# A change to a kernel

A Trainium2 kernel in raw Bass. Each change is traced through the code before it is run; then its result is given, and at the end why.

## The inputs

From the reference program:

~~~python
kernel_name = 'mk_recurrent_d2_jaxref_r8_8caf19'
~~~

The reference program's inputs, by name, type and shape:

~~~text
L0_attn_x: float32 [16, 256, 128]
L0_attn_W_w: float32 [384, 128]
L0_attn_W_b: float32 [384]
L0_attn_proj_w: float32 [128, 128]
L0_attn_proj_b: float32 [128]
L0_attn_ln_g: float32 [128]
L0_attn_ln_b: float32 [128]
L0_attn_rpb: float32 [511, 16]
L0_ffn_gate_W: float32 [128, 8]
L0_ffn_gate_b: float32 [8]
L0_ffn_W1: float32 [8, 128, 512]
L0_ffn_b1: float32 [8, 512]
L0_ffn_W2: float32 [8, 512, 128]
L0_ffn_b2: float32 [8, 128]
L1_attn_W_Q: float32 [128, 128]
L1_attn_W_K: float32 [128, 128]
L1_attn_W_V: float32 [128, 128]
L1_ffn_Wr: float32 [128, 8]
L1_ffn_rb: float32 [8]
L1_ffn_W1: float32 [8, 128, 256]
L1_ffn_W2: float32 [8, 256, 128]
L1_ffn_W3: float32 [8, 128, 256]
L1_ffn_Ws1: float32 [128, 256]
L1_ffn_Ws2: float32 [256, 128]
L1_ffn_Ws3: float32 [128, 256]
~~~

## The kernel

This version passes the check below. Parts that the changes do not touch are left out, as marked.

~~~python
from contextlib import ExitStack
import numpy as np
import concourse.bass as bass
from concourse import mybir
F32 = mybir.dt.float32
BF16 = mybir.dt.bfloat16
I32 = mybir.dt.int32
ALU = mybir.AluOpType
ACT = mybir.ActivationFunctionType
X = mybir.AxisListType.X
P = 128
B, S = 16, 256
NT = B * S // P
GT = 4
NG = NT // GT
H, HD = 16, 8
E = 8
F0 = 512
F1 = 256
SLOTS = 256
SHARED = B * S // SLOTS
ROUTED0 = (B * S + E * (SLOTS - 1)) // SLOTS
ROUTED1 = (2 * B * S + E * (SLOTS - 1)) // SLOTS
# ... lines 24 to 26 left out
XROW = P + 16
WCOLS1 = 6 * P
FIRST = 13
TOPS = 4
OF_DVE1 = tuple(range(6, B))
GATES = (0, 3, 1, 4, 2, 5, 6, 7)
LN_EPS = 1e-5
BIG = 1e30
# ... lines 35 to 41 stand in the diff
class Sems:
    before = None
    def __init__(self, nc, _):
        self.nc, self.stack, self.all = nc, ExitStack(), []
        self.old, Sems.before = Sems.before, self
    def __call__(self, name):
        self.all.append(self.stack.enter_context(self.nc.semaphore(name)))
        return self.all[-1]
# ... lines 50 to 57 left out
class Bias:
    def __init__(self, nc, ctx):
        self.q = ctx.enter_context(nc.sbuf_tensor("bias_q", [P, H, S], F32))
def build_constants(nc, R, D, bias):
    with ExitStack() as ctx:
# ... lines 63 to 66 left out
        bias_in, stats_ok, mv_ok = sem("c_bias_in"), sem("c_stats_ok"), sem("c_mv_ok")
        eps_ok, rstd_ok = sem("c_eps_ok"), sem("c_rstd_ok")
# ... lines 69 to 72 left out
        loads = [(R.gate_w[0][:], D["gate_W"]), (R.gate_w[1][:], D["Wr"]),
                 (R.gb[:], bass.AP(tensor=D["gate_b"].tensor, offset=0, ap=[[0, P], [1, E]])),
                 (R.rb[:], bass.AP(tensor=D["rb"].tensor, offset=0, ap=[[0, P], [1, E]])),
                 (R.w_qkv[:], D["w_qkv"]), (R.b_qk[:], D["b_qk"]),
                 (R.b_v[:], D["b_v"]), (R.w_proj[:], D["w_proj"]),
                 (R.b_proj[:], bass.AP(tensor=D["b_proj"].tensor, offset=0, ap=[[0, P], [1, P]])),
                 (R.ln_g[:], bass.AP(tensor=D["ln_g"].tensor, offset=0, ap=[[0, P], [1, P]])),
                 (R.ln_b[:], bass.AP(tensor=D["ln_b"].tensor, offset=0, ap=[[0, P], [1, P]])),
                 (R.w_x1[:], D["w_x1"])]
        @block.sync
        def _(sp):
# ... lines 84 to 87 left out
            sp.dma_start(bias.q[:], D["rpb_rows"]).then_inc(bias_in, 16)
# ... lines 89 to 91 left out
        def _(pool):
            pool.memset(R.blank[:], 0.0).then_inc(flags, 1)
            pool.memset(R.xn[:, :, P:XROW], 0.0).then_inc(flags, 1)
# ... lines 95 to 117 left out
        def _(dve):
            dve.memset(R.zero32[:], 0.0)
            dve.wait_ge(x_in, 16)
            with dve.Fori(0, NG) as g:
                for k in range(GT):
                    dve.bn_stats(stats[:, bass.ds(GT * g + k, 1), :], R.x[:, GT * g + k, :]).then_inc(stats_ok, 1)
            dve.wait_ge(stats_ok, NT)
            for t in range(NT):
                dve.bn_aggr(R.mean_var[:, t, :], stats[:, t, :]).then_inc(mv_ok, 1)
            dve.wait_ge(loaded, 16 * len(loads))
            dve.tensor_copy(bv_wide[:], R.b_v[:].to_broadcast([P, P])).then_inc(bv_wide_ok, 1)
# ... lines 129 to 134 left out
def wait_if(eng, sem, value):
    if not isinstance(value, int) or value > 0:
        eng.wait_ge(sem, value)
# ... lines 138 to 141 left out
def row_rstd(pool, R, mv_ok, eps_ok, rstd_ok):
    pool.wait_ge(mv_ok, NT)
    pool.tensor_tensor(R.var_eps[:], R.mean_var[:, :, 1], R.eps[:].to_broadcast([P, NT]), ALU.add).then_inc(eps_ok, 1)
    pool.wait_ge(eps_ok, 1)
    pool.tensor_tensor(R.rstd[:], R.var_eps[:], R.neg_half[:].to_broadcast([P, NT]), ALU.pow).then_inc(rstd_ok, 1)
def layer_norm_gate(nc, R, D, bias):
    tag = "n0_"
    with ExitStack() as ctx:
        sem = Sems(nc, ctx)
        ctx.callback(sem.done)
        def sb(name, shape, dt=F32):
            return ctx.enter_context(nc.sbuf_tensor(tag + name, shape, dt))
        xn = [sb(f"xn{u}", [P, GT, P]) for u in range(2)]
        xt = [sb(f"xt{u}", [P, GT * P]) for u in range(2)]
# ... lines 156 to 158 left out
        turned, xt_ok = sem.pair(tag + "turned"), sem.pair(tag + "xt_ok")
# ... lines 160 to 164 left out
        def _(sp):
            sem.clear_old(sp)
            def pair(sp, j):
                for u in range(2):
# ... lines 169 to 172 left out
                    sp.dma_start(R.xt[:, bass.ds(GT * P * g, GT * P)], xt[u][:]).then_inc(xt_kept[u], 16)
# ... lines 174 to 178 left out
        def _(dve):
            def centre(dve, j):
                for u in range(2):
                    wait_if(dve, turned[u], j)
                    wait_if(dve, xn_kept[u], 16 * j)
                    for k in range(GT):
                        t = GT * (2 * j + u) + k
                        dve.tensor_scalar(xn[u][:, k, :], R.x[:, t, :], R.mean_var[:, t, 0:1],
                                          R.rstd[:, bass.ds(t, 1)], ALU.subtract, ALU.mult).then_inc(xn_ok[u], 1)
# ... lines 188 to 212 left out
        def _(pe):
            def turn(pe, j):
                for u in range(2):
# ... lines 216 to 219 left out
                    mm.then_inc(turned[u], 1)
# ... lines 221 to 233 left out
        def _(act):
            def pair(act, j):
                for u in range(2):
                    wait_if(act, turned[u], j + 1)
                    wait_if(act, gated[u], j)
                    wait_if(act, xt_kept[u], 16 * j)
                    act.activation(xt[u][:], pt[u][:], ACT.Copy).then_inc(xt_ok[u], 1)
            pairs_of_groups(act, pair)
def route(nc, R, D, layer, f):
# ... lines 243 to 245 left out
    with ExitStack() as ctx:
        sem = Sems(nc, ctx)
        ctx.callback(sem.done)
        def sb(name, shape, dt=F32):
            return ctx.enter_context(nc.sbuf_tensor(tag + name, shape, dt))
# ... lines 251 to 258 left out
        tiles, last, start = sb("tiles", [P, E]), sb("last", [P, E]), sb("start", [P, E])
        before = sb("before", [P, ROUTED1, E])
# ... lines 261 to 265 left out
        zeroed = sem(tag + "zeroed")
        if layer == 1:
# ... lines 268 to 272 left out
            down_ok, y_ok = sem(tag + "down_ok"), sem(tag + "y_ok")
# ... lines 274 to 325 left out
        def _(sp):
            sem.clear_old(sp)
            if layer == 0:
                sp.wait_ge(zeroed, blank_slots(sp, R, D["slots0"], ROUTED0, zeroed))
        @block.gpsimd
        def _(pool):
# ... lines 332 to 336 left out
            else:
                for i in range(SHARED0):
# ... lines 339 to 341 left out
                    pool.tensor_tensor(hid[u][:], lin[u][:], pre[u][:], ALU.mult).then_inc(hid_ok, 1)
        @block.scalar
        def _(act):
            def read_up(i):
# ... lines 346 to 349 left out
                act.activation(lin[u][:], ph[u][0][:], ACT.Copy).then_inc(read_ok, 1)
            def read_y(i):
                act.wait_ge(down_ok, i + 1)
                act.activation(f.shared[:, 2 * i:2 * i + 2, :], py[i % 2][:, 0:2 * P].rearrange("p (k d) -> p k d", k=2),
                               ACT.Copy).then_inc(y_ok, 1)
# ... lines 355 to 361 left out
        def _(pe):
# ... lines 363 to 369 left out
            def down(i):
                u = i % 2
                wait_if(pe, y_ok, i - 1)
                pe.wait_ge(hid_ok, i + 1)
                for k in range(2):
                    for c in range(2):
                        at = c * SLOTS + k * P
# ... lines 377 to 394 left out
def blank_slots(eng, R, slots, tiles, done):
    n = 4
    for i in range(0, tiles, n):
        m = (min(i + n, tiles) - i) * SLOTS // P
        eng.dma_start(slots[i * SLOTS:i * SLOTS + m * P, 0:P].rearrange("(n p) d -> p n d", p=P),
                      R.blank[:].unsqueeze(1).to_broadcast([P, m, P])).then_inc(done, 16)
    return 16 * -(-tiles // n)
# ... lines 402 to 405 left out
def experts0(nc, R, D):
    tag = "e0_"
    tiles, ahead, C = ROUTED0, AHEAD[0], F0 // P
    with ExitStack() as ctx:
        sem = Sems(nc, ctx)
        ctx.callback(sem.done)
        def sb(name, shape, n=2, dt=F32):
            return [ctx.enter_context(nc.sbuf_tensor(f"{tag}{name}{u}", shape, dt)) for u in range(n)]
# ... lines 414 to 424 left out
        py = [ctx.enter_context(nc.psum_tensor(f"{tag}py{u}", [P, 512], F32)) for u in range(2)]
        in_ok = [sem(f"{tag}in_ok{r}") for r in range(ahead)]
        stored = [sem(f"{tag}stored{r}") for r in range(ahead)]
        turned, x_ok, up_ok, pre_ok = sem(tag + "turned"), sem(tag + "x_ok"), sem(tag + "up_ok"), sem(tag + "pre_ok")
        hid_ok, down_ok, y_ok = sem(tag + "hid_ok"), sem(tag + "down_ok"), sem(tag + "y_ok")
# ... lines 430 to 432 left out
        def over_tiles(eng, do, until=rounds, begin=0):
            at = begin
            if begin == 0:
                for r in range(ahead):
                    do(eng, 0, r)
                at = 1
# ... lines 439 to 449 left out
        def load(sp, j, r):
# ... lines 451 to 456 left out
            sp.dma_start(b_down[r][:], D["b2"][bass.ds(e, 1), :].to_broadcast([P, P])).then_inc(in_ok[r], 16)
        @block.sync
        def _(sp):
# ... lines 460 to 463 left out
            def tile(sp, j, r):
                i = ahead * j + r
                sp.wait_ge(y_ok, i + 1)
# ... lines 467 to 473 left out
        def turn(pe, j, r):
# ... lines 475 to 479 left out
            mm.then_inc(turned, 1)
# ... lines 481 to 490 left out
        def down(pe, j, r):
            i, u = ahead * j + r, r % 2
            wait_if(pe, y_ok, i - 1)
# ... lines 494 to 511 left out
        def x_copy(act, j, r):
            j, r, i = ring(j, r)
            act.wait_ge(turned, i + 1)
            wait_if(act, up_ok, 2 * (i - 1))
            act.activation(x_t[r % 2][:], pt[:, 0:SLOTS], ACT.Copy).then_inc(x_ok, 1)
# ... lines 517 to 535 left out
        def vector_up(dve, j, r):
# ... lines 537 to 539 left out
            for n in range(2):
                dve.wait_ge(up_ok, 2 * i + n + 1)
                wait_if(dve, hid_ok, 2 * (i - 1))
                dve.tensor_tensor(pre[u][:, 2 * n:2 * n + 2, :], ph[u][n][:],
                                  w[r][:, b_up + 2 * n:b_up + 2 * n + 2].unsqueeze(2).to_broadcast([P, 2, SLOTS]),
                                  ALU.add).then_inc(pre_ok, 1)
        def vector_down(dve, j, r):
# ... lines 547 to 550 left out
            dve.tensor_tensor(y_out[r][:], got, b_down[r][:].unsqueeze(1).to_broadcast([P, 2, P]), ALU.add
                              ).then_inc(y_ok, 1)
# ... lines 553 to 560 left out
def combine0(nc, R, D, f):
# ... lines 562 to 564 left out
    with ExitStack() as ctx:
# ... lines 566 to 568 left out
        def sb(name):
            return [ctx.enter_context(nc.sbuf_tensor(f"{tag}{name}{r}", [P, P], F32)) for r in range(ring)]
# ... lines 571 to 575 left out
        stats_ok, mv_ok = sem(tag + "stats_ok"), sem(tag + "mv_ok")
        eps_ok, rstd_ok = sem(tag + "eps_ok"), sem(tag + "rstd_ok")
        xn_ok, turned, xt_ok = sem(tag + "xn_ok"), sem(tag + "turned"), sem(tag + "xt_ok")
# ... lines 579 to 581 left out
        def _(pool):
            def inverse_std(o):
                tiles = slice(octet * o, octet * (o + 1))
                pool.wait_ge(mv_ok, octet * (o + 1))
                pool.tensor_tensor(R.var_eps[:, tiles], R.mean_var[:, tiles, 1], R.eps[:].to_broadcast([P, octet]),
                                   ALU.add).then_inc(eps_ok, 1)
                pool.wait_ge(eps_ok, o + 1)
                pool.tensor_tensor(R.rstd[:, tiles], R.var_eps[:, tiles], R.neg_half[:].to_broadcast([P, octet]),
                                   ALU.pow).then_inc(rstd_ok, 1)
# ... lines 591 to 608 left out
        def _(act):
            def copy_xt(g):
                act.wait_ge(turned, g + 1)
                act.activation(R.xt[:, GT * P * g:GT * P * (g + 1)], pt[g % 2][:], ACT.Copy).then_inc(xt_ok, 1)
# ... lines 613 to 625 left out
        def _(pe):
            def turn(g):
# ... lines 628 to 632 left out
                mm.then_inc(turned, 1)
            def router(g):
# ... lines 635 to 637 left out
                for k in range(GT):
                    t = GT * g + k
                    mm = pe.matmul(pg[g % 2][:, k * E:(k + 1) * E], R.xt[:, t * P:(t + 1) * P], R.gate_w[1][:],
# ... lines 641 to 648 left out
        def _(dve):
            def add(t):
# ... lines 651 to 654 left out
                dve.tensor_tensor(prod[r][:], R.s[:, t, :], gate[r][:], ALU.mult).then_inc(prod_ok, 1)
# ... lines 656 to 658 left out
                dve.tensor_tensor(R.x[:, t, :], R.x[:, t, :], prod[r][:], ALU.add).then_inc(x_ok, 1)
                if t:
                    aggregate(t - 1)
            def statistics(t):
                dve.wait_ge(x_ok, t + 1)
                dve.bn_stats(stats[:, t, :], R.x[:, t, :]).then_inc(stats_ok, 1)
            def aggregate(t):
                dve.wait_ge(stats_ok, t + 1)
                dve.bn_aggr(R.mean_var[:, t, :], stats[:, t, :]).then_inc(mv_ok, 1)
            def centre(t):
                dve.wait_ge(rstd_ok, t // octet + 1)
                dve.tensor_scalar(R.xn[:, t, 0:P], R.x[:, t, :], R.mean_var[:, t, 0:1], R.rstd[:, t:t + 1],
                                  ALU.subtract, ALU.mult).then_inc(xn_ok, 1)
            def logits(g):
                dve.wait_ge(gated, g + 1)
                dve.tensor_scalar(R.logits[:, GT * g:GT * (g + 1), :],
                                  pg[g % 2][:, 0:GT * E].rearrange("p (k e) -> p k e", e=E), SCALE1, None, ALU.mult
                                  ).then_inc(logits_ok, 1)
            for t in range(NT + behind):
                if t < NT:
                    add(t)
                if t == NT - 1:
                    statistics(t)
                    aggregate(t)
                if t >= behind:
                    centre(t - behind)
                    if (t - behind) % GT == GT - 1 and t - behind >= 2 * GT:
                        logits((t - behind) // GT - 2)
            logits(NG - 2)
# ... lines 688 to 695 stand in the diff
        def sb(name, shape, dt=F32):
            return ctx.enter_context(nc.sbuf_tensor(tag + name, shape, dt))
        def ps(name):
            return ctx.enter_context(nc.psum_tensor(tag + name, [P, 512], F32))
        part = [sb(f"part{u}", [P, PARTS, 2 * S], BF16) for u in range(2)]
        qst = [sb(f"qst{u}", [KROWS, H, S], BF16) for u in range(2)]
        kst = [sb(f"kst{u}", [KROWS, H, S], BF16) for u in range(2)]
        va = [sb(f"va{u}", [P, 2, 2, 2, QUAD, 32]) for u in range(2)]
        low = [sb(f"low{r}", [P, QUAD, P]) for r in range(args)]
        high = [sb(f"high{r}", [P, QUAD, S]) for r in range(args)]
        top = [sb(f"top{r}", [P, 2, QUAD]) for r in range(args)]
        prob = [[sb(f"prob{u}{x}", [P, S + P]) for x in range(QUAD)] for u in range(2)]
        o_raw, o_n, o_t = sb("o_raw", [P, 2, S]), sb("o_n", [P, 2, P]), sb("o_t", [P, S])
        rden = sb("rden", [P, 2 * H])
# ... lines 710 to 723 stand in the diff
        y = p_misc[:, S:2 * S].rearrange("p (t d) -> p t d", t=2)
        def at_parts(b, k, f):
            return ((b % 2 * 2 + k) * 2 + f) * PARTS * P // 2 * S
        def spill(sp, b):
            u = b % 2
            sp.wait_ge(s["part3"], b + 1)
            for f in range(2):
                wait_if(sp, stacked[u][f], 64 * (b // 2))
# ... lines 732 to 736 left out
        def stack(sp, b, f):
            u = b % 2
            wait_if(sp, s["scored"], H * (b - 2) + HALF * (f + 1))
            sp.wait_ge(spilled[u][f], 32 * (b // 2 + 1))
            heads = slice(HALF * f, HALF * (f + 1))
            src = bass.AP(tensor=D["parts"].tensor, offset=at_parts(b, 1, f),
                          ap=[[0, PARTS], [HALF * S, PARTS * HD], [1, HALF * S]])
            sp.dma_start(kst[u][:, heads, :], src).then_inc(stacked[u][f], 16)
            for i in range(PARTS):
                src = bass.AP(tensor=D["parts"].tensor, offset=at_parts(b, 0, f) + i * P // 2 * S,
# ... lines 747 to 752 stand in the diff
            for b in range(B):
# ... lines 754 to 775 stand in the diff
            b, h = m // quads, QUAD * (m % quads) + x
# ... lines 777 to 797 stand in the diff
            pe.transpose(bank[:, S:S + P], high[r][:, x, P:S], R.ident[:]).then_inc(s["turned"], 1)
# ... lines 799 to 806 stand in the diff
                    pe.wait_ge(s["ones_ok"], 4)
                wait_if(pe, s["o_raw_ok"], b)
            def early(x, start, stop):
                return pe.matmul(p_o[32 * x:32 * (x + 1), S * i2:S * (i2 + 1)], va[b % 2][:, 0, i1, i2, x, :],
                                 prob[m % 2][x][:, 0:S], start=start, stop=stop)
            def late(x):
                return pe.matmul(p_o[32 * x:32 * (x + 1), S * i2 + P:S * (i2 + 1)], va[b % 2][:, 1, i1, i2, x, :],
                                 prob[m % 2][x][:, S:S + P], start=False, stop=False)
            if i1 == 0:
                for x in range(QUAD):
                    early(x, True, False)
            for x in range(QUAD):
                mm = late(x)
            if i1 == 1:
                for x in range(QUAD):
                    mm = early(x, False, True)
# ... lines 823 to 829 stand in the diff
                    mm = pe.transpose(p_misc[:, at:at + P], o_raw[:, i2, q * P:(q + 1) * P], R.ident[:])
            mm.then_inc(s["o_turned"], 1)
        def turn_on(pe, b):
            pe.wait_ge(s["on_ok"], b + 1)
            for q in range(2):
                mm = pe.transpose(p_misc[:, q * P:(q + 1) * P], o_n[:, q, :], R.ident[:])
            mm.then_inc(s["on_turned"], 1)
        def project_o(pe, b):
            pe.wait_ge(s["o_t_ok"], b + 1)
            for q in range(2):
                mm = pe.matmul(p_misc[:, S + q * P:S + (q + 1) * P], o_t[:, q * P:(q + 1) * P], R.w_proj[:],
                               start=True, stop=True)
            mm.then_inc(s["projected"], 1)
        @block.tensor
        def _(pe):
            for b in range(3):
                project(pe, b)
                if b == 0:
                    values(pe, 0)
            for m in range(2):
                for x in range(QUAD):
                    score(pe, m, x)
            for n in range(last + 8):
                b, g = divmod(n, quads)
                for x in range(QUAD):
                    if n + 2 < last:
# ... lines 856 to 865 stand in the diff
                    turn_on(pe, b - 1)
                if g == 3 and 0 <= b - 1 < B:
                    project_o(pe, b - 1)
                if 1 <= n <= last:
                    weigh(pe, n - 1)
        def first_part(act, b):
            act.wait_ge(s["qk_mm"], b + 1)
            for f in range(2):
                wait_if(act, spilled[b % 2][f], 32 * (b // 2))
            for k in range(2):
                act.activation(part[b % 2][:, 0, k * S:(k + 1) * S], p_qk[:, k * S:(k + 1) * S], ACT.Identity,
                               bias=R.b_qk[:, k:k + 1]).then_inc(s["part1"], 1)
        def second_part(act, b):
            act.wait_ge(s["rest_ok"], 2 * (b + 1))
            act.activation(part[b % 2][:, 1, :], p_qk[:], ACT.Copy).then_inc(s["part2"], 1)
        def read_v(act, b):
            act.wait_ge(s["v_mm"], b + 1)
            wait_if(act, s["weighed"], quads * (b - 1))
            if b < 2:
                act.wait_ge(s["ones_ok"], 4)
            for k in range(2):
# ... lines 887 to 893 stand in the diff
            act.wait_ge(s["max_ok"], 2 * (QUAD * m + x + 1))
# ... lines 895 to 910 stand in the diff
            act.activation(o_raw[:].rearrange("p i q -> p (i q)"), p_o[:], ACT.Copy).then_inc(s["o_raw_ok"], 1)
        def copy_ot(act, b):
            act.wait_ge(s["on_turned"], b + 1)
            wait_if(act, s["projected"], b)
            act.activation(o_t[:], p_misc[:, 0:S], ACT.Copy).then_inc(s["o_t_ok"], 1)
        @block.scalar
        def _(act):
            for b in range(3):
                first_part(act, b)
# ... lines 920 to 947 stand in the diff
                                         ).then_inc(s["rest_ok"], 1)
        def third_part(dve, b):
            dve.wait_ge(s["part2"], b + 1)
            dve.tensor_tensor(part[b % 2][:, 2, :], p_qk[:], part[b % 2][:, 1, :], ALU.subtract
                              ).then_inc(s["part3"], 1)
        def row_max(dve, m, x):
            h, r = QUAD * (m % quads) + x, m % args
            n = QUAD * m + x
            if x == 0:
# ... lines 957 to 963 stand in the diff
            dve.wait_ge(s["o_turned"], b + 1)
            got = p_misc[:].rearrange("p (n c) -> p n c", c=2 * HD)
            dve.reciprocal(rden[:].unsqueeze(2), got[:, :, HD:HD + 1]).then_inc(s["rden_ok"], 1)
            dve.wait_ge(s["rden_ok"], b + 1)
            wait_if(dve, s["on_turned"], b)
            dve.tensor_tensor(o_n[:].rearrange("p q (n d) -> p (q n) d", d=HD), got[:, :, 0:HD],
                              rden[:].unsqueeze(2).to_broadcast([P, 2 * H, HD]), ALU.mult).then_inc(s["on_ok"], 1)
# ... lines 971 to 976 stand in the diff
        def aggregate(dve, b):
            dve.wait_ge(s["stats_ok"], 2 * (b + 1))
# ... lines 979 to 994 stand in the diff
                    row_max(dve, m, x)
# ... lines 996 to 1036 stand in the diff
                pool.memset(va[u][:], 0.0).then_inc(s["zeros_ok"], 1)
            pool.wait_ge(s["zeros_ok"], 2)
            for u in range(2):
                for k in range(2):
                    whole = va[u][:, k, :, :, :, :]
                    ones = bass.AP(tensor=whole.tensor, offset=whole.offset + HD,
                                   ap=[whole.ap[0], [2 * QUAD * 32 + 2 * HD, 2], [32, 2 * QUAD]])
                    pool.memset(ones, 1.0).then_inc(s["ones_ok"], 1)
            pool.memset(tails[:], 0.0).then_inc(s["tails_ok"], 1)
# ... lines 1046 to 1057 stand in the diff
    tag = "h1_"
    tiles, ahead, C = ROUTED1, AHEAD[1], F1 // P
    with ExitStack() as ctx:
        sem = Sems(nc, ctx)
        ctx.callback(sem.done)
        def sb(name, shape, n=None, dt=F32):
            if n is None:
                return ctx.enter_context(nc.sbuf_tensor(tag + name, shape, dt))
            return [ctx.enter_context(nc.sbuf_tensor(f"{tag}{name}{u}", shape, dt)) for u in range(n)]
        w = sb("w", [P, WCOLS1], ahead)
        x_in = sb("x_in", [P, 2, XROW], ahead)
        y_out = sb("y_out", [P, 2, P], ahead)
        x_t = sb("x_t", [P, SLOTS], 2)
        hid, pre = sb("hid", [P, C, SLOTS], 2), sb("pre", [P, C, SLOTS], 2)
# ... lines 1072 to 1074 left out
        prob, decayed = sb("prob", [P, 2, S]), sb("decayed", [P, 2, S])
        prob_t = sb("prob_t", [P, 2, S], 2)
        top = sb("top", [P, 2, GT, P], TOPS)
        hit, best = sb("hit", [P, NT, E]), sb("best", [P, NT])
        top_logit = sb("top_logit", [P, NT], 2)
        bank = [ctx.enter_context(nc.psum_tensor(f"{tag}k{n}", [P, 512], F32)) for n in range(8)]
        pt, ph, py = bank[0], [[bank[1], bank[2]], [bank[3], bank[4]]], [bank[5], bank[6]]
        p_v, p_a, p_b, p_s, p_p, p_o = bank[0], bank[1], bank[2], bank[3:5], bank[5:7], bank[7]
        s = {n: sem(tag + n) for n in (
            "sh_up", "sh_pre", "sh_hid", "sh_down", "sh_y",
            "turned", "x_ok", "up_ok", "pre_ok", "hid_ok", "down_ok", "y_ok",
            "steps", "diff_ok", "exps", "renamed",
            "qk_mm", "along_ok", "across_ok", "qk_ok", "v_mm", "v_ok", "scored", "max_ok", "prob_ok",
            "decayed_ok", "p_turned", "p_turned_ok", "summed", "rden_ok", "s_ok",
# ... lines 1089 to 1095 left out
        own = range(SHARED0, SHARED)
        n_own = len(own)
        first, rest = range(0, FIRST), range(FIRST, B)
# ... lines 1099 to 1103 left out
        def load_x(sp, i):
            r = i % ahead
            wait_if(sp, sent[r], 32 * (i // ahead))
            sp.dma_start(x_in[r][:], D["slots1"][SLOTS * i:SLOTS * (i + 1), :].rearrange("(t p) d -> p t d", p=P)
                         ).then_inc(x_ready[r], 16)
        def load_top(sp, g):
            r = g % TOPS
            wait_if(sp, s["mixed"], GT * (g - TOPS + 1))
            for n in range(2):
                at = n * B * S + GT * P * g
# ... lines 1114 to 1119 left out
        def _(sp):
# ... lines 1121 to 1136 left out
            for b in range(B):
                if b in OF_DVE1:
                    sp.wait_ge(s["dve_x"], 1 + OF_DVE1.index(b))
# ... lines 1140 to 1144 left out
        def _(pool):
# ... lines 1146 to 1148 left out
            def send_out(i):
                r = i % ahead
                pool.wait_ge(s["y_ok"], i + 1)
# ... lines 1152 to 1155 left out
            def decay_it(b):
                pool.wait_ge(s["prob_ok"], 2 * (b + 1))
                wait_if(pool, s["p_turned"], b)
                pool.tensor_tensor(decayed[:], prob[:], f.decay[:], ALU.mult).then_inc(s["decayed_ok"], 1)
            def gated(b):
                g, of = b // 2, slice(2 * b, 2 * b + 2)
                pool.wait_ge(s["gate_ok"], GATES.index(g) + 1)
                pool.wait_ge(s["s_ok"], 2 * (b + 1))
# ... lines 1164 to 1166 left out
                pool.tensor_tensor(R.x[:, of, :], R.x[:, of, :], R.s[:, of, :], ALU.add).then_inc(s["pool_x"], 1)
            halves = [range(0, NT // 2), range(NT // 2, NT)]
            def pace(n):
                if 2 <= n < 2 * n_own and n % 2 == 0:
                    pool.wait_ge(s["sh_down"], n // 2)
                if n >= 2 * n_own and (n - 2 * n_own) % 3 == 0:
                    pool.wait_ge(s["scored"], min((n - 2 * n_own) // 3 + 1, FIRST))
# ... lines 1174 to 1207 left out
        def turn(pe, i):
# ... lines 1209 to 1211 left out
            if i == 0:
                pe.wait_ge(s["v_ok"], FIRST)
            for k in range(2):
                mm = pe.transpose(pt[:, k * P:(k + 1) * P], x_in[r][:, k, 0:P], R.ident[:])
            mm.then_inc(s["turned"], 1)
        def up(pe, i):
# ... lines 1218 to 1223 left out
            if i == 1:
                pe.wait_ge(s["prob_ok"], 2 * FIRST)
# ... lines 1226 to 1229 left out
        def down(pe, i):
            r, u = i % ahead, i % 2
            wait_if(pe, s["y_ok"], i - 1)
# ... lines 1233 to 1252 left out
        def values(pe, b):
            wait_if(pe, s["v_ok"], b)
            if b == FIRST:
                pe.wait_ge(s["x_ok"], tiles)
            for k in range(2):
                at = S * b + k * P
                mm = pe.matmul(p_v[:, k * P:(k + 1) * P], R.xt[:, at:at + P], R.w_x1[:, 4 * P:5 * P],
                               start=True, stop=True)
            mm.then_inc(s["v_mm"], 1)
        def score(pe, b):
            u = b % 2
            pe.wait_ge(s["qk_ok"], b + 1)
            wait_if(pe, s["prob_ok"], 2 * (b - 1))
# ... lines 1266 to 1270 left out
            mm.then_inc(s["scored"], 1)
        def turn_p(pe, b):
# ... lines 1273 to 1277 left out
            if b == FIRST:
                pe.wait_ge(s["y_ok"], tiles)
# ... lines 1280 to 1284 left out
        def weigh(pe, b):
            u = b % 2
            pe.wait_ge(s["p_turned_ok"], b + 1)
            pe.wait_ge(s["v_ok"], b + 1)
            wait_if(pe, s["s_ok"], 2 * b)
# ... lines 1290 to 1335 left out
        def x_copy(act, i):
            act.wait_ge(s["turned"], i + 1)
            wait_if(act, s["up_ok"], i - 1)
            act.activation(x_t[i % 2][:], pt[:, 0:SLOTS], ACT.Copy).then_inc(s["x_ok"], 1)
# ... lines 1340 to 1344 left out
        def read_v(act, b):
            u = b % 2
            act.wait_ge(s["v_mm"], b + 1)
            wait_if(act, s["summed"], b - 1)
            act.activation(v[u][:].rearrange("p t d -> p (t d)"), p_v[:, 0:S], ACT.Copy).then_inc(s["v_ok"], 1)
        def exponent(act, b):
            act.wait_ge(s["max_ok"], b + 1)
            wait_if(act, s["decayed_ok"], b)
            wait_if(act, s["rden_ok"], b)
            for k in range(2):
                act.activation(prob[:, k, :], p_s[b % 2][:, k * S:(k + 1) * S], ACT.Exp, bias=neg_max[:, k:k + 1],
                               accum_out=total[:, k:k + 1]).then_inc(s["prob_ok"], 1)
# ... lines 1357 to 1362 left out
        def out(act, b):
            act.wait_ge(s["summed"], b + 1)
            act.wait_ge(s["rden_ok"], b + 1)
            for k in range(2):
                act.activation(R.s[:, 2 * b + k, :], p_o[:, k * P:(k + 1) * P], ACT.Copy,
                               scale=rden[b % 2][:, k:k + 1]).then_inc(s["s_ok"], 1)
        def gate_all(act):
            act.wait_ge(s["mixed"], NT)
            for g in GATES:
                of = slice(GT * g, GT * (g + 1))
                act.activation(f.shared[:, of, :], f.shared[:, of, :], ACT.Silu).then_inc(s["gate_ok"], 1)
# ... lines 1374 to 1387 left out
        def _(act):
            for i in own:
                sh_gate(act, i)
            for n in range(2):
                act.wait_ge(s["diff_ok"], n + 1)
                act.activation(R.weight[n][:], top_logit[n][:], ACT.Exp).then_inc(s["exps"], 1)
# ... lines 1394 to 1404 left out
        def sh_mult(dve, i):
# ... lines 1406 to 1408 left out
            dve.tensor_tensor(hid[u][:].rearrange("p c s -> p (c s)"), ph[u][0][:],
                              pre[u][:].rearrange("p c s -> p (c s)"), ALU.mult).then_inc(s["sh_hid"], 1)
# ... lines 1411 to 1415 left out
        def mult(dve, i):
# ... lines 1417 to 1421 left out
            dve.tensor_tensor(hid[u][:].rearrange("p c s -> p (c s)"), ph[u][0][:],
                              pre[u][:].rearrange("p c s -> p (c s)"), ALU.mult).then_inc(s["hid_ok"], 1)
        def read_y(dve, i):
# ... lines 1425 to 1427 left out
            dve.tensor_copy(y_out[r][:], py[u][:, 0:2 * P].rearrange("p (k d) -> p k d", k=2)
                            ).then_inc(s["y_ok"], 1)
        def rotate(dve, b):
            dve.wait_ge(s["qk_mm"], b + 1)
            wait_if(dve, s["qk_ok"], b)
            dve.tensor_tensor(along[:], p_a[:], f.cos_sin[:, 0, :], ALU.mult).then_inc(s["along_ok"], 1)
            dve.tensor_tensor(across[:], p_b[:], f.cos_sin[:, 1, :], ALU.mult).then_inc(s["across_ok"], 1)
        def add_across(dve, b):
            dve.wait_ge(s["across_ok"], b + 1)
            wait_if(dve, s["scored"], b - 1)
# ... lines 1438 to 1502 left out
        def _(dve):
# ... lines 1504 to 1519 left out
            for n, b in enumerate(OF_DVE1):
                of = slice(2 * b, 2 * b + 2)
# ... lines 1522 to 1529 left out
        def sb(name, shape):
            return ctx.enter_context(nc.sbuf_tensor("f_" + name, shape, F32))
# ... lines 1532 to 1538 left out
        self.scattered, self.zeroed = sem("scattered"), sem("zeroed")
        self.arrived = [sem(f"arrived{r}") for r in range(8)]
        def sb(name, shape, dt=F32):
            return ctx.enter_context(nc.sbuf_tensor("k_" + name, shape, dt))
        self.x, self.xn, self.s = sb("x", [P, NT, P]), sb("xn", [P, NT, XROW]), sb("s", [P, NT, P])
        self.xt = sb("xt", [P, B * S])
        self.gate_w = [sb(f"gate_w{n}", [P, E]) for n in range(2)]
        self.gb, self.rb = sb("gb", [P, E]), sb("rb", [P, E])
        self.w_qkv, self.b_qk, self.b_v = sb("w_qkv", [P, 3 * P]), sb("b_qk", [P, 2]), sb("b_v", [P, 1])
        self.w_proj, self.b_proj = sb("w_proj", [P, P]), sb("b_proj", [P, P])
        self.ln_g, self.ln_b = sb("ln_g", [P, P]), sb("ln_b", [P, P])
# ... lines 1550 to 1554 left out
        self.blank = sb("blank", [P, P])
        self.mean_var, self.var_eps, self.rstd = sb("mean_var", [P, NT, 2]), sb("var_eps", [P, NT]), sb("rstd", [P, NT])
# ... lines 1557 to 1563 left out
def build(nc, D):
    D["slots0"] = nc.dram_tensor("slots0", [ROUTED0 * SLOTS, P], F32, kind="Internal").ap()
    D["slots1"] = nc.dram_tensor("slots1", [ROUTED1 * SLOTS, XROW], F32, kind="Internal").ap()
    D["slots_out"] = nc.dram_tensor("slots_out", [ROUTED0 * SLOTS, P], F32, kind="Internal").ap()
    D["tok1"] = nc.dram_tensor("tok1", [(2 * B + ROUTED1) * S, P], F32, kind="Internal").ap()
    D["parts"] = nc.dram_tensor("parts", [2 * PARTS * 2 * P, S], BF16, kind="Internal").ap()
    Sems.before = None
    with ExitStack() as ctx:
        R = Resident(nc, ctx)
        with ExitStack() as first:
            bias = Bias(nc, first)
# ... lines 1575 to 1583 left out
def xpos_tables():
    f = np.float32
    scale_vec = (np.arange(0, P, 2, dtype=f) + f(0.4 * P)) / f(1.4 * P)
    scale = scale_vec[None, :] ** (np.arange(S, dtype=f) / f(512.0))[:, None]
# ... lines 1588 to 1595 left out
def kernel(**inputs):
# ... lines 1597 to 1632 left out
    D = {k: nc.dram_tensor("in_" + k, v.shape, mybir.dt.from_np(v.dtype), kind="ExternalInput").ap()
         for k, v in arrays.items()}
    D["out"] = nc.dram_tensor("out_0", (B * S, P), F32, kind="ExternalOutput").ap()
# ... lines 1636 to 1639 left out
~~~

## The check

Each version is built for the chip and then run in the instruction-level simulator with its race detector on. The run must end, and the outputs must be finite and agree with the reference within bounds. A version can fail by a data race, a semaphore race, a deadlock, NaN or inf, wrong values, a read of memory that it has not written, or a refusal by the build. The simulator fills memory that was never written with NaN and refuses most reads of bytes that still belong to an earlier tile. The race detector takes semaphore waits and drains, with what follows from them, as order. Queue order serves between TensorE's matmuls and transposes, except in the row-tile case below; on another engine it does not order a compute instruction's write after an earlier compute instruction's read, whatever the distance. It also counts as data races, when nothing orders them, two engines on one PSUM bank and 32-partition quadrant, reads included; two matmuls from different row tiles of one tiling mode into one bank and quadrant; and two Pool instructions in which different Q7 cores both read or both write the same 16 partitions, the cores being counted from each operand's start partition. A wait on an engine's compute instruction covers its earlier compute instructions. Most reads of SBUF or PSUM bytes last written under another tensor's name are refused, padding included.

## Change 1, to the kernel above

~~~diff
--- before.py
+++ after.py
@@ -35,7 +35,7 @@
 PARTS = 3
 KROWS = PARTS * PARTS * HD
 QUAD = 4
-OF_DVE = 8
+EXP_FIRST = (3,)
 HALF = H // 2
 SCALE0 = -float(1.0 / np.sqrt(np.float32(P)))
 SCALE1 = 1.0 / float(np.sqrt(P))
@@ -688,8 +688,9 @@
             logits(NG - 1)
 def attention0(nc, R, D, bias):
     tag = "a0_"
-    quads, args = H // QUAD, 3
+    quads, args, banks = H // QUAD, 3, 3
     last = B * quads
+    subtracted = QUAD - len(EXP_FIRST)
     with ExitStack() as ctx:
         sem = Sems(nc, ctx)
         ctx.callback(sem.done)
@@ -710,14 +711,14 @@
         stats, mean_var = sb("stats", [P, 2, 6]), sb("mean_var", [P, 2, 2])
         tails = sb("tails", [P, 2 * ROUTED1, XROW - P])
         var_eps, rstd = sb("var_eps", [P, 2]), sb("rstd", [P, 2])
-        yn, yg = sb("yn", [P, 2, P]), sb("yg", [P, 2, P])
-        p_qk, p_misc, p_v, p_o = ps("p_qk"), ps("p_misc"), ps("p_v"), ps("p_o")
-        p_s = [ps(f"p_s{r}") for r in range(2)]
+        yg = sb("yg", [P, 2, P])
+        p_qk, p_misc, p_o = ps("p_qk"), ps("p_misc"), ps("p_o")
+        p_s = [ps(f"p_s{r}") for r in range(banks)]
         p_t = [ps(f"p_t{r}") for r in range(2)]
         s = {n: sem(tag + n) for n in (
             "zeros_ok", "ones_ok", "tails_ok", "qk_mm", "part1", "part2", "part3", "rest_ok", "v_mm", "v_ok", "scored", "max_ok",
-            "exp_ok", "turned", "act_prob_ok", "dve_prob_ok", "weighed", "o_raw_ok", "o_turned", "rden_ok", "on_ok", "on_turned",
-            "o_t_ok", "projected", "y_ok", "stats_ok", "mv_ok", "eps_ok", "rstd_ok", "yn_ok", "yg_ok", "s_ok")}
+            "low_ok", "exp_ok", "turned", "prob_ok", "weighed", "o_raw_ok", "o_turned", "rden_ok", "on_ok", "on_turned",
+            "o_t_ok", "projected", "y_ok", "stats_ok", "mv_ok", "eps_ok", "rstd_ok", "yg_ok", "s_ok")}
         spilled = [[sem(f"{tag}spilled{u}{f}") for f in range(2)] for u in range(2)]
         stacked = [[sem(f"{tag}stacked{u}{f}") for f in range(2)] for u in range(2)]
         block = ctx.enter_context(nc.Block())
@@ -747,6 +748,12 @@
                               ap=[[0, PARTS], [HALF * S, HD], [1, HALF * S]])
                 sp.dma_start(qst[u][PARTS * HD * i:PARTS * HD * (i + 1), heads, :], src
                              ).then_inc(stacked[u][f], 16)
+        def blank_piece(sp, n):
+            rows = ROUTED1 * SLOTS // P
+            of = range(n * rows // (B - 2), (n + 1) * rows // (B - 2))
+            to = D["slots1"][P * of[0]:P * (of[-1] + 1), :].rearrange("(n p) d -> p n d", p=P)
+            sp.dma_start(to[:, :, 0:P], R.blank[:].unsqueeze(1).to_broadcast([P, len(of), P])).then_inc(R.zeroed, 16)
+            sp.dma_start(to[:, :, P:XROW], tails[:, of[0]:of[-1] + 1, :]).then_inc(R.zeroed, 16)
         @block.sync
         def _(sp):
             sem.clear_old(sp)
@@ -754,22 +761,26 @@
                 spill(sp, b)
                 stack(sp, b, 0)
                 stack(sp, b, 1)
-                if b == 3:
-                    blank = blank_slots(sp, R, D["slots1"], ROUTED1, R.zeroed)
+                if b == 2:
                     sp.wait_ge(s["tails_ok"], 2)
-                    sp.dma_start(D["slots1"][:, P:XROW].rearrange("(n p) d -> p n d", p=P), tails[:]
-                                 ).then_inc(R.zeroed, 16)
-            sp.wait_ge(R.zeroed, blank + 16)
+                if b >= 2:
+                    blank_piece(sp, b - 2)
+            sp.wait_ge(R.zeroed, 16 * 2 * (B - 2))
         def project(pe, b):
             wait_if(pe, s["part3"], b)
+            if b >= 3:
+                pe.wait_ge(s["v_ok"], 2 * (b - 1))
             pe.matmul(p_qk[:, 0:S], R.w_qkv[:, 0:P], R.xt[:, S * b:S * (b + 1)], start=True, stop=True)
             pe.matmul(p_qk[:, S:2 * S], R.w_qkv[:, P:2 * P], R.xt[:, S * b:S * (b + 1)], start=True, stop=True
                       ).then_inc(s["qk_mm"], 1)
+        def values_in(b):
+            return p_qk if b else p_o
         def values(pe, b):
-            wait_if(pe, s["v_ok"], 2 * b)
+            if b:
+                pe.wait_ge(s["part3"], min(b + 2, B))
             for k in range(2):
                 at = S * b + k * P
-                mm = pe.matmul(p_v[:, k * P:(k + 1) * P], R.xt[:, at:at + P], R.w_qkv[:, 2 * P:3 * P],
+                mm = pe.matmul(values_in(b)[:, k * P:(k + 1) * P], R.xt[:, at:at + P], R.w_qkv[:, 2 * P:3 * P],
                                start=True, stop=True)
             mm.then_inc(s["v_mm"], 1)
         def score(pe, m, x):
@@ -777,21 +788,17 @@
             n = H * b + h
             if h % HALF == 0:
                 pe.wait_ge(stacked[b % 2][h // HALF], 64 * (b // 2 + 1))
-            wait_if(pe, s["max_ok"], 2 * (n - 1))
+            wait_if(pe, s["max_ok"], 2 * (n - banks + 1))
             q, k = qst[b % 2][:, h, :], kst[b % 2][:, h, :]
-            pe.matmul(p_s[n % 2][:, 0:S], q[:, P:S], k, start=True, stop=True)
-            pe.matmul(p_s[n % 2][:, S:S + P], q[:, 0:P], k[:, 0:P], start=True, stop=True).then_inc(s["scored"], 1)
-        def copied_by(n):
-            return "dve" if n % OF_DVE == OF_DVE - 1 else "act"
-        def wait_copied(eng, n):
-            who = copied_by(n)
-            of_dve = n // OF_DVE
-            eng.wait_ge(s[who + "_prob_ok"], of_dve + 1 if who == "dve" else n + 1 - of_dve)
+            pe.matmul(p_s[n % banks][:, 0:S], q[:, P:S], k, start=True, stop=True)
+            pe.matmul(p_s[n % banks][:, S:S + P], q[:, 0:P], k[:, 0:P], start=True, stop=True).then_inc(s["scored"], 1)
         def turn(pe, m, x):
             n = QUAD * m + x
-            pe.wait_ge(s["exp_ok"], 2 * (n + 1))
-            if n >= 2:
-                wait_copied(pe, n - 2)
+            if x in EXP_FIRST:
+                pe.wait_ge(s["exp_ok"], 2 * (len(EXP_FIRST) * m + EXP_FIRST.index(x) + 1))
+            else:
+                pe.wait_ge(s["low_ok"], 2 * (m + 1))
+            wait_if(pe, s["prob_ok"], n - 1)
             r, bank = m % args, p_t[n % 2]
             pe.transpose(bank[:, 0:P], low[r][:, x, :], R.ident[:])
             pe.transpose(bank[:, P:S], high[r][:, x, 0:P], R.ident[:])
@@ -799,8 +806,7 @@
         def weigh(pe, m):
             b, g = divmod(m, quads)
             i2, i1 = divmod(g, 2)
-            for x in range(QUAD):
-                wait_copied(pe, QUAD * m + x)
+            pe.wait_ge(s["prob_ok"], QUAD * (m + 1))
             if g == 0:
                 pe.wait_ge(s["v_ok"], 2 * (b + 1))
                 if b < 2:
@@ -823,7 +829,7 @@
             mm.then_inc(s["weighed"], 1)
         def turn_o(pe, b):
             pe.wait_ge(s["o_raw_ok"], b + 1)
-            wait_if(pe, s["yn_ok"], 2 * b)
+            wait_if(pe, s["yg_ok"], 2 * b)
             for q in range(2):
                 for i2 in range(2):
                     at = (2 * q + i2) * P
@@ -856,10 +862,10 @@
                         score(pe, n + 2, x)
                     if n < last:
                         turn(pe, n, x)
+                if g == 1 and b + 1 < B:
+                    values(pe, b + 1)
                 if g == 2 and 3 <= b + 3 < B:
                     project(pe, b + 3)
-                if g == 3 and b + 1 < B:
-                    values(pe, b + 1)
                 if g == 1 and 0 <= b - 1 < B:
                     turn_o(pe, b - 1)
                 if g == 2 and 0 <= b - 1 < B:
@@ -887,7 +893,8 @@
                 whole = va[b % 2][:, k, :, :, :, :]
                 own = bass.AP(tensor=whole.tensor, offset=whole.offset,
                               ap=[whole.ap[0], [2 * QUAD * 32 + 2 * HD, 2], [32, 2 * QUAD], [1, HD]])
-                act.activation(own, p_v[:, k * P:(k + 1) * P].rearrange("p (i m d) -> p i m d", i=2, d=HD), ACT.Copy
+                act.activation(own, values_in(b)[:, k * P:(k + 1) * P].rearrange("p (i m d) -> p i m d", i=2, d=HD),
+                               ACT.Copy
                                ).then_inc(s["v_ok"], 1)
         def exponent(act, m, x):
             r = m % args
@@ -895,16 +902,15 @@
             for t, arg in ((1, high[r]), (0, low[r])):
                 act.activation(arg[:, x, :], arg[:, x, :], ACT.Exp, bias=top[r][:, t, x:x + 1], scale=-1.0
                                ).then_inc(s["exp_ok"], 1)
-        def copy_prob(eng, m, x, who):
+        def numerator(act, m, x):
             n = QUAD * m + x
-            if copied_by(n) != who:
-                return
-            eng.wait_ge(s["turned"], n + 1)
-            wait_if(eng, s["weighed"], m - 1)
-            if who == "act":
-                eng.activation(prob[m % 2][x][:], p_t[n % 2][:, 0:S + P], ACT.Copy).then_inc(s["act_prob_ok"], 1)
+            act.wait_ge(s["turned"], n + 1)
+            wait_if(act, s["weighed"], m - 1)
+            if x in EXP_FIRST:
+                act.activation(prob[m % 2][x][:], p_t[n % 2][:, 0:S + P], ACT.Copy).then_inc(s["prob_ok"], 1)
             else:
-                eng.tensor_copy(prob[m % 2][x][:], p_t[n % 2][:, 0:S + P]).then_inc(s["dve_prob_ok"], 1)
+                act.activation(prob[m % 2][x][:], p_t[n % 2][:, 0:S + P], ACT.Exp, scale=-1.0
+                               ).then_inc(s["prob_ok"], 1)
         def copy_o(act, b):
             act.wait_ge(s["weighed"], quads * (b + 1))
             wait_if(act, s["o_turned"], b)
@@ -920,28 +926,28 @@
                 second_part(act, b)
                 if b == 0:
                     read_v(act, 0)
-            for x in range(QUAD):
+            for x in EXP_FIRST:
                 exponent(act, 0, x)
             for n in range(last + 8):
                 b, g = divmod(n, quads)
                 for x in range(QUAD):
-                    if n + 1 < last:
-                        exponent(act, n + 1, x)
                     if n < last:
-                        copy_prob(act, n, x, "act")
-                    if x == 0 and g == 0 and b > 0 and b < B:
-                        read_v(act, b)
+                        numerator(act, n, x)
+                    if n + 1 < last and x + 2 - QUAD in range(len(EXP_FIRST)):
+                        exponent(act, n + 1, EXP_FIRST[x + 2 - QUAD])
+                    if x == 0 and g == 2 and b + 1 < B:
+                        read_v(act, b + 1)
                     if x == 0 and g == 1 and 0 <= b - 1 < B:
                         copy_o(act, b - 1)
                     if x == 0 and g == 3 and 0 <= b - 1 < B:
                         copy_ot(act, b - 1)
-                    if x == 0 and g == 3 and b + 3 < B:
+                    if x == 1 and g == 3 and b + 3 < B:
                         first_part(act, b + 3)
                     if x == 1 and g == 0 and 3 <= b + 2 < B:
                         second_part(act, b + 2)
-        def rest(dve, b):
+        def rest(dve, b, of):
             dve.wait_ge(s["part1"], 2 * (b + 1))
-            for k in range(2):
+            for k in of:
                 cols = slice(k * S, (k + 1) * S)
                 dve.scalar_tensor_tensor(out=p_qk[:, cols], in0=p_qk[:, cols], scalar=R.b_qk[:, k:k + 1],
                                          in1=part[b % 2][:, 0, cols], op0=ALU.add, op1=ALU.subtract
@@ -957,7 +963,7 @@
                 wait_if(dve, s["turned"], QUAD * (m - args + 1))
             dve.wait_ge(s["scored"], n + 1)
             for t, cols, at, out in ((1, slice(0, S), slice(0, S), high[r]), (0, slice(S, S + P), slice(P, S), low[r])):
-                dve.tensor_tensor_reduce(out=out[:, x, :], in0=p_s[n % 2][:, cols], in1=bias.q[:, h, at],
+                dve.tensor_tensor_reduce(out=out[:, x, :], in0=p_s[n % banks][:, cols], in1=bias.q[:, h, at],
                                          scale=1.0, scalar=3.0e38, op0=ALU.add, op1=ALU.min,
                                          accum_out=top[r][:, t, x:x + 1]).then_inc(s["max_ok"], 1)
         def normalise(dve, b):
@@ -971,6 +977,7 @@
         def residual(dve, b):
             dve.wait_ge(s["projected"], b + 1)
             dve.tensor_tensor(y, y, R.s[:, 2 * b:2 * b + 2, :], ALU.add).then_inc(s["y_ok"], 1)
+        def measure(dve, b):
             dve.wait_ge(s["y_ok"], b + 1)
             for k in range(2):
                 dve.bn_stats(stats[:, k, :], y[:, k, :]).then_inc(s["stats_ok"], 1)
@@ -979,16 +986,20 @@
             wait_if(dve, s["eps_ok"], b)
             for k in range(2):
                 dve.bn_aggr(mean_var[:, k, :], stats[:, k, :]).then_inc(s["mv_ok"], 1)
-        def centre(dve, b):
+        def centre(dve, b, k):
+            dve.wait_ge(s["mv_ok"], 2 * (b + 1))
+            wait_if(dve, s["s_ok"], 2 * b)
+            dve.scalar_tensor_tensor(out=yg[:, k, :], in0=y[:, k, :], scalar=mean_var[:, k, 0:1], in1=R.ln_g[:],
+                                     op0=ALU.subtract, op1=ALU.mult).then_inc(s["yg_ok"], 1)
+        def affine(dve, b, k):
+            dve.wait_ge(s["yg_ok"], 2 * b + k + 1)
             dve.wait_ge(s["rstd_ok"], b + 1)
-            wait_if(dve, s["yg_ok"], b)
-            for k in range(2):
-                dve.tensor_scalar(yn[:, k, :], y[:, k, :], mean_var[:, k, 0:1], rstd[:, k:k + 1],
-                                  ALU.subtract, ALU.mult).then_inc(s["yn_ok"], 1)
+            dve.scalar_tensor_tensor(out=R.s[:, 2 * b + k, :], in0=yg[:, k, :], scalar=rstd[:, k:k + 1], in1=R.ln_b[:],
+                                     op0=ALU.mult, op1=ALU.add).then_inc(s["s_ok"], 1)
         @block.vector
         def _(dve):
             for b in range(2):
-                rest(dve, b)
+                rest(dve, b, (0, 1))
                 third_part(dve, b)
             for m in range(2):
                 for x in range(QUAD):
@@ -996,41 +1007,43 @@
             for n in range(last + 8):
                 b, g = divmod(n, quads)
                 if n == 0:
-                    rest(dve, 2)
+                    rest(dve, 2, (0, 1))
                     third_part(dve, 2)
                 for x in range(QUAD):
                     if n + 2 < last:
                         row_max(dve, n + 2, x)
-                    if n < last:
-                        copy_prob(dve, n, x, "dve")
-                    if x == 0 and g == 2 and 0 <= b - 1 < B:
+                    if 0 <= b - 2 < B:
+                        if (g, x) == (0, 0):
+                            residual(dve, b - 2)
+                        if (g, x) == (0, 1):
+                            measure(dve, b - 2)
+                        if (g, x) == (0, 2):
+                            aggregate(dve, b - 2)
+                        if (g, x) in ((1, 0), (1, 1)):
+                            centre(dve, b - 2, x)
+                        if (g, x) in ((1, 2), (1, 3)):
+                            affine(dve, b - 2, x - 2)
+                    if (g, x) == (2, 0) and 0 <= b - 1 < B:
                         normalise(dve, b - 1)
-                    if x == 0 and g == 0 and 0 <= b - 2 < B:
-                        residual(dve, b - 2)
-                    if x == 1 and g == 0 and 0 <= b - 2 < B:
-                        aggregate(dve, b - 2)
-                    if x == 0 and g == 1 and 0 <= b - 2 < B:
-                        centre(dve, b - 2)
-                    if x == 2 and g == 3 and b + 3 < B:
-                        rest(dve, b + 3)
-                    if x == 3 and g == 0 and 3 <= b + 2 < B:
+                    if (g, x) in ((3, 2), (3, 3)) and b + 3 < B:
+                        rest(dve, b + 3, (x - 2,))
+                    if (g, x) == (0, 3) and 3 <= b + 2 < B:
                         third_part(dve, b + 2)
+        def subtract_max(pool, m):
+            r = m % args
+            pool.wait_ge(s["max_ok"], 2 * (QUAD * m + subtracted))
+            for t, arg, w in ((1, high[r], S), (0, low[r], P)):
+                pool.tensor_tensor(arg[:, 0:subtracted, :], arg[:, 0:subtracted, :],
+                                   top[r][:, t, 0:subtracted].unsqueeze(2).to_broadcast([P, subtracted, w]),
+                                   ALU.subtract).then_inc(s["low_ok"], 1)
         def inverse_std(pool, b):
             pool.wait_ge(s["mv_ok"], 2 * (b + 1))
             pool.tensor_tensor(var_eps[:], mean_var[:, :, 1], R.eps[:].to_broadcast([P, 2]), ALU.add
                                ).then_inc(s["eps_ok"], 1)
             pool.wait_ge(s["eps_ok"], b + 1)
-            wait_if(pool, s["yn_ok"], 2 * b)
+            wait_if(pool, s["s_ok"], 2 * b)
             pool.tensor_tensor(rstd[:], var_eps[:], R.neg_half[:].to_broadcast([P, 2]), ALU.pow
                                ).then_inc(s["rstd_ok"], 1)
-        def affine(pool, b):
-            pool.wait_ge(s["yn_ok"], 2 * (b + 1))
-            wait_if(pool, s["s_ok"], b)
-            pool.tensor_tensor(yg[:], yn[:], R.ln_g[:].unsqueeze(1).to_broadcast([P, 2, P]), ALU.mult
-                               ).then_inc(s["yg_ok"], 1)
-            pool.wait_ge(s["yg_ok"], b + 1)
-            pool.tensor_tensor(R.s[:, 2 * b:2 * b + 2, :], yg[:], R.ln_b[:].unsqueeze(1).to_broadcast([P, 2, P]),
-                               ALU.add).then_inc(s["s_ok"], 1)
         @block.gpsimd
         def _(pool):
             for u in range(2):
@@ -1046,12 +1059,14 @@
             pool.wait_ge(s["tails_ok"], 1)
             pool.iota(tails[:, :, 0:1].bitcast(I32), [[P, 2 * ROUTED1], [0, 1]], base=2 * B * S, channel_multiplier=1
                       ).then_inc(s["tails_ok"], 1)
+            for m in range(2):
+                subtract_max(pool, m)
             for n in range(last + 8):
                 b, g = divmod(n, quads)
+                if n + 2 < last:
+                    subtract_max(pool, n + 2)
                 if g == 0 and 0 <= b - 2 < B:
                     inverse_std(pool, b - 2)
-                if g == 1 and 0 <= b - 2 < B:
-                    affine(pool, b - 2)
                 if g % 2 == 1 and b < B:
                     scatter(pool, R, D, (2 * b + g // 2,))
 def second_half(nc, R, D, f):
~~~

### Trace

**Step 1. Hunks in order.**
- `OF_DVE` gives way to `EXP_FIRST = (3,)`; `subtracted` is 3.
- `banks = 3`; `p_v` and `yn` go, `p_s` grows to three banks.
- Semaphores `low_ok` and `prob_ok` come; `act_prob_ok`, `dve_prob_ok` and `yn_ok` go.
- `slots1` is blanked in 14 pieces, by `blank_piece`.
- `values` writes `p_o` for b=0 and `p_qk` otherwise; `project` gains a `v_ok` wait.
- `score`, `turn` and `weigh` get new counts; `turn_o` waits on `yg_ok`; `values` moves to g==1.
- ACT: `numerator` replaces `copy_prob`; `read_v` and `first_part` move.
- DVE: `rest` is split; `measure`, `centre` and `affine` are rearranged.
- Pool: `subtract_max` is added, `affine` removed, and `inverse_std` waits on `s_ok`.

**Step 2. PSUM space.** `p_qk`, `p_misc`, `p_o`, three `p_s` and two `p_t` make 8 banks of 2 KiB, which is all that exists and equals the former 4+2+2. SBUF shrinks by `yn`.

**Step 3. Blanking.** ROUTED1 = (8192+2040)//256 = 39, so `rows` is 78, the middle size of `tails`. Piece 0 is range(0,5), piece 1 is range(5,11), piece 13 is range(72,78); they tile 0..77. `tails[p,n]` holds 2·B·S + 128n + p, and the row mapping `(n p)` starts at 128·of[0], so the numbers agree. SP runs b=2..15: 28 DMAs, 448 in all, equal to `16 * 2 * (B - 2)`. Only the full count is waited on, as completion order demands. `tails_ok` 2 is met before the first piece. Could `scatter` wait on `R.zeroed`? Its body is left out. With the old blanking, issued only at b==3, scatters starting at n=1 evidently served other rows; nothing printed ties them to `zeroed`.

**Step 4. Sharing `p_qk`.** PE order: project 0, values 0 (in `p_o`), project 1, project 2; at n=1 values(1) with part3≥3; at n=2 project(3) with part3≥3 and v_ok≥4. So values(1) overwrites only after third_part(2), and project(3) only after read_v(1). In the middle, values(b+1) at n=4b+1 waits part3≥b+3, covering project(b+2), the latest issued; project(b+3) waits v_ok≥2(b+2), covering read_v(b+1).

The last trip is suspicious: values(15) at n=57 waits only part3≥16, and no project lies between it and values(14). What orders it after read_v(14)? ACT runs that at n=54, x=0. At n=57, before values, PE's turn(57,3) waits prob_ok≥230, an ACT numerator of m=57, issued after read_v(14). ACT is a strict FIFO and a wait on its instruction covers earlier ones. That orders the read.

**Step 5. `p_o` for values(0).** read_v(0) reads it; weigh(0) at g==0 does `pe.wait_ge(s["v_ok"], 2 * (b + 1))`, so v_ok≥2 precedes the first `early` with start=True. The data were copied by then.

**Step 6. `va` reuse.** read_v(b+1) at n=4b+2 waits weighed≥4b, meaning weigh(4b−1), the last user of that parity, issued by PE at n=4b. Neither a race nor a cycle.

**Step 7. Scores.** score n writes bank n%3 after max_ok≥2(n−2), so row_max n−3 has ended. For n=3 that is 2. DVE reads another bank than PE writes.

**Step 8. Pool subtraction.** `subtract_max(m)` waits max_ok≥2(4m+3): both row_max halves for x=0..2. It reads `top[r][:, t, 0:3]` while row_max(m,3) may write column 3; the bytes differ. ACT's exponent handles x=3 only. All operands are SBUF, start at partition 0 and use the same Q7 split, so the Trainium skill's GPSIMD warning about cross-core reads does not bite. The broadcast [P,3,w] matches both inputs. PE turn x<3 waits low_ok≥2(m+1), both instructions; x=3 waits exp_ok≥2(m+1).

Reuse of ring slot r: row_max(m,0) waits turned≥4(m−2), so turns of m−3 are done, and those turns waited for Pool and ACT. `high`, `low` and `top` are all covered.

**Step 9. Values of the softmax.** row_max leaves negated logits and their minimum. exponent gives exp(top−arg). For x<3 the query's `top` is subtracted before the transpose, then `scale=-1.0` under Exp gives exp(top−arg). A mask of order 1e30 stays finite and goes to 0. The transpose fills 0:384 of the bank and ACT reads `0:S + P`, all written. Exp without a bias appears already in second_half.

**Step 10. `prob` and `p_t`.** turn n waits prob_ok≥n−1, so numerator n−2 has read the same bank. numerator waits weighed≥m−1, freeing `prob[m%2]`. weigh waits prob_ok≥4(m+1). One engine increments `prob_ok`.

**Step 11. Layer norm.** residual(b) writes y; measure waits y_ok; aggregate waits stats_ok. centre waits mv_ok≥2(b+1), and s_ok≥2b before rewriting `yg`. affine waits yg_ok≥2b+k+1 and rstd_ok≥b+1. Only one tensor input of centre is PSUM. The result is ((y−mean)·g)·rstd + b.

Same-engine write after read: `stats` is rewritten after centre(b−1) waited mv_ok; `mean_var` after affine(b−1) waited yg_ok, with eps_ok for Pool; `R.s` is written after measure waited y_ok. On Pool, `var_eps` is rewritten after mv_ok of b, whose DVE chain passed rstd_ok of b−1; `rstd` waits s_ok≥2b. turn_o(b) overwrites y after yg_ok≥2b, both centres of b−1, its last readers.

**Step 12. Cycles.** At n=4b+1 PE's turn_o(b−1) needs centre x=1, behind row_max(n+2,1), whose score PE issued earlier in that iteration. Pool at n=4b runs subtract(n+2), then inverse_std, which needs DVE (0,2); DVE needs rstd only at (1,2). PE turn(n) needs Pool trip n−2. DVE rest at (3,2) needs first_part at ACT x=1, which needs turn(4b+3,1); its score needs row_max of trip 4b+2. project(b+3) needs read_v(b+1) at ACT x=0 of the same trip, after turns already issued. At startup, ACT's second_part(2) needs DVE rest(2) at n=0, which follows only row_max of m=0,1, fed by the PE prologue. In the tail, n reaches 71, finishing b−2=15. No cycle appears.

**Step 13. Weighing.** No fault was found. The riskiest new access is values(15) over values(14) in `p_qk`, closed by `wait_if(pe, s["prob_ok"], n - 1)` ahead of it. The remaining doubt lies in the hidden `scatter`. The forecast is a pass.

Verdict before the run: it passes the check (chance of passing: 85 in 100).

### Result

The version passed the check. It also gave the right result on a Trainium2 chip.

## Why change 1 passed

A near version failed with a data race:

~~~text
PsumBankConflict: PSUM bank conflict (core 0): DVE READ(a0_p_qk) and the earlier Activation READ(a0_p_qk) both use PSUM bank 0, partitions 0-31, and nothing orders them: the earlier instruction is Activation instruction #10 and engine DVE is only synchronized with Activation instructions through #9.
Prior Instruction I-4087 : ACT Activation out=[dt.bfloat16@a0_part0_set+256:[[1536, 128], [1, 256]]] in=[dt.float32@a0_p_qk_set+256:[[512, 128], [1, 256]], dt.float32@k_b_qk_set+1:[[2, 128], [1, 1]], 1, 0] func=ActivationFunctionType.Identity  update:S[a0_part1]++1
[cut]
~~~

From that version to this one:

~~~diff
--- before.py
+++ after.py
@@ -947,6 +947,6 @@
                         second_part(act, b + 2)
         def rest(dve, b, of):
+            dve.wait_ge(s["part1"], 2 * (b + 1))
             for k in of:
-                dve.wait_ge(s["part1"], 2 * b + k + 1)
                 cols = slice(k * S, (k + 1) * S)
                 dve.scalar_tensor_tensor(out=p_qk[:, cols], in0=p_qk[:, cols], scalar=R.b_qk[:, k:k + 1],
~~~

The easiest place to break was the split `rest`. `first_part` reads `p_qk` with two ACT instructions, one per half, each adding 1 to `part1`. `rest` then reads and overwrites the same bank on DVE, now with one half per call at (3,2) and (3,3). The halves share no columns, but they share a bank and its quadrants.

The rule comes from the task's check and from the Trainium skill's PSUM page: two engines on one bank and quadrant conflict, reads included, even at disjoint columns. Both ACT reads must therefore end before the first DVE half. `dve.wait_ge(s["part1"], 2 * (b + 1))` stands before `for k in of:` and demands that of either call.

The near version waited `2 * b + k + 1` inside the loop. For k=0 that is only the first ACT read. The message shows the consequence: DVE is synchronized through Activation #9, while #10, the read of `a0_p_qk_set+256`, is unordered with a DVE read of bank 0. The DVE instruction is not printed; it is likely the k=0 half of `rest`.

The other new use of that bank, `values` in `p_qk`, is held by `part3`, `v_ok` and, for values(15), the `prob_ok` wait in `turn`.

The trace in hindsight. The forecast was right. Step 4 carried most of it: it ordered the shared `p_qk` between `project`, `values` and `read_v`, with values(15) held by prob_ok≥230. One gap remains: step 12 met `rest` only as a possible cycle, and no step tested its `part1` wait against the second ACT read of the same bank, the place where the near version failed.

Step 3 rested on the left-out `scatter`, guessing that it "evidently served other rows". Step 9 took a mask of order 1e30 that no printed line applies. The passing run settles both doubts for this version's outcome, without showing those lines.

To carry over. When work on a PSUM bank is split into column halves, check that the wait before the first half covers the other engine's accesses to the whole bank and quadrant, not just to those columns.
